# A change to a kernel

A Trainium2 kernel in Tile for eight cores. Each change is traced through the code before it is run; then its result is given, and at the end why.

## The inputs

From the reference program:

~~~python
kernel_name = 'mk_seq_postln_d1_jaxref_r8_1719be'
_drawn_inputs = setup_float32
def setup_float32(seed: int=0):
    np.random.seed(seed)
    _w = jnp.asarray
    def _L0_attn_setup():
        import jax, jax.numpy as jnp
        import numpy as np
        import math
        N_HEADS = 16
        WINDOW_SIZE = 128
        DILATION = 4
        def _sparse_mask(S, window, dilation):
            i = jnp.arange(S)[:, None]
            j = jnp.arange(S)[None, :]
            win = (j <= i) & (j >= i - window + 1)
            base = i - window - dilation
            dil = (j <= base) & (jnp.mod(base - j, dilation) == 0)
            return win | dil
        key = jax.random.key(0)
        k1, k2, k3 = jax.random.split(key, 3)
        B, S, D = (2, 256, 128)
        x = jax.random.normal(k1, (B, S, D), dtype=jnp.float32)
        qkv = 0.01 * jax.random.normal(k2, (3 * D, D), dtype=jnp.float32)
        wo = 0.01 * jax.random.normal(k3, (D, D), dtype=jnp.float32)
        return {'x': x, 'qkv': qkv, 'wo': wo}
    _L0_attn_in = _L0_attn_setup()
    def _L0_ffn_setup():
        import jax, jax.numpy as jnp
        import numpy as np
        NUM_EXPERTS = 8
        TOP_K = 2
        D = 128
        H = 4 * D
        B, S = (4, 256)
        key = jax.random.key(0)
        ks = jax.random.split(key, 8)
        s = 0.02
        return {'x': jax.random.normal(ks[0], (B, S, D), dtype=jnp.float32), 'gate_w': jax.random.normal(ks[1], (NUM_EXPERTS, D), dtype=jnp.float32) * s, 'gate_b': jnp.zeros((NUM_EXPERTS,), dtype=jnp.float32), 'w1': jax.random.normal(ks[2], (NUM_EXPERTS, D, H), dtype=jnp.float32) * s, 'b1': jnp.zeros((NUM_EXPERTS, H), dtype=jnp.float32), 'w2': jax.random.normal(ks[3], (NUM_EXPERTS, H, D), dtype=jnp.float32) * s, 'b2': jnp.zeros((NUM_EXPERTS, D), dtype=jnp.float32)}
    _L0_ffn_in = _L0_ffn_setup()
    _d = {'L0_attn_x': _L0_attn_in['x'], 'L0_attn_qkv': _L0_attn_in['qkv'], 'L0_attn_wo': _L0_attn_in['wo'], 'L0_ffn_gate_w': _L0_ffn_in['gate_w'], 'L0_ffn_gate_b': _L0_ffn_in['gate_b'], 'L0_ffn_w1': _L0_ffn_in['w1'], 'L0_ffn_b1': _L0_ffn_in['b1'], 'L0_ffn_w2': _L0_ffn_in['w2'], 'L0_ffn_b2': _L0_ffn_in['b2']}
    _x0 = _d['L0_attn_x']
    _d['L0_attn_x'] = jax.random.normal(jax.random.fold_in(jax.random.key(0), 1), (8, 512, 128), dtype=_x0.dtype)
    del _x0
    return _d
def setup_float32(seed=0):
    import zlib
    import numpy as np
    out = dict(_drawn_inputs(seed))
    spreads = {'L0_ffn_gate_b': (0.0, 0.1), 'L0_ffn_b1': (0.0, 0.485), 'L0_ffn_b2': (0.0, 0.1)}
    factors = {'L0_attn_qkv': 8.0, 'L0_attn_wo': 8.0}
    for name, (base, spread) in spreads.items():
        noise = np.random.default_rng([zlib.crc32(name.encode()), seed]).standard_normal(out[name].shape)
        drawn = base * np.exp(spread * noise) if base else spread * noise
        out[name] = jnp.asarray(drawn.astype(out[name].dtype))
    for name, factor in factors.items():
        out[name] = (out[name] * factor).astype(out[name].dtype)
    return out
def setup_inputs():
    return {k: jnp.asarray(v).astype(jnp.bfloat16) for k, v in setup_float32(0).items()}
~~~

## The kernel

This version passes the check below. Lines that stand in the diff are not repeated here, as marked.

~~~python
import numpy as np
import ml_dtypes
from concourse import mybir, bass
from concourse.libnrt import (
    PhysicalAddress,
    get_dma_mask_from_physical,
    logical_to_physical_core_id,
)
from concourse.kernels.custom_comms.operand import DstId, remote_transfer
ACT = mybir.ActivationFunctionType
ALU = mybir.AluOpType
BF = mybir.dt.bfloat16
F32 = mybir.dt.float32
I32 = mybir.dt.int32
CORES = [list(range(8))]
INV_SQRT_DH = float(1.0 / np.sqrt(8.0))
EPS = 1e-5
def input_shard_spec():
    return {"L0_attn_x": (("core_a", "core_b", "hbm"), None, None)}
def _consts():
    p = np.arange(128)
    tok = 4 * (p % 32) + p // 32
    kt, qt = tok[:, None], tok[None, :]
# ... lines 24 to 45 stand in the diff
def kernel(tc, ins, outs):
    nc = tc.nc
    cb_np, cf_np = _consts()
    cb_d = nc.inline_tensor(cb_np, name="consts_bf")
    cf_d = nc.inline_tensor(cf_np, name="consts_f")
    x_in = ins["L0_attn_x"]
    out = outs[0]
# ... lines 53 to 301 stand in the diff
~~~

## The check

Each version is built for the chip and then run in the instruction-level simulator with its race detector on. The run must end, and the outputs must be finite and agree with the reference within bounds. A version can fail by a data race, a semaphore race, a deadlock, NaN or inf, wrong values, a read of memory that it has not written, or a refusal by the build. The simulator fills memory that was never written with NaN and refuses most reads of bytes that still belong to an earlier tile. Tile gives a tile its slot at its first write; tiles of one tag take their slots in the order in which the code first writes them, while other ready work may be reordered; a deadlock over slots is found when the kernel is built.

## Change 1, to the kernel above

~~~diff
--- before.py
+++ after.py
@@ -24,22 +24,22 @@
     d = 128 + qt - kt
     off = (d < 128) | ((d >= 132) & (d % 4 == 0))
     diag = qt >= kt
-    res = (p[:, None] // 32) == (p[None, :] // 32)
-    ident = np.eye(128)
-    heads = np.zeros((128, 4))
+    bf = np.concatenate([np.eye(128), off, diag], axis=1).astype(ml_dtypes.bfloat16)
+    cols = np.zeros((128, 8))
     for m in range(4):
-        heads[(p // 8) % 4 == m, m] = 1.0
-    bf = np.concatenate([ident, off, diag, res], axis=1).astype(ml_dtypes.bfloat16)
-    f = np.concatenate([ident, heads], axis=1).astype(np.float32)
-    return bf, f
+        cols[(p // 8) % 4 == m, m] = 1.0
+        cols[p // 32 == m, 4 + m] = 1.0
+    return bf, cols.astype(np.float32)
+ORDER = (1, 3, 2, 0)
+SLOT = {ib: s for s, ib in enumerate(ORDER)}
 def rsqrt(nc, pool, out, v, n):
     half = pool.tile([128, n], F32, name="rs_half", bufs=2)
     t = pool.tile([128, n], F32, name="rs_t", bufs=2)
     ve = pool.tile([128, n], F32, name="rs_ve", bufs=2)
     nc.vector.tensor_scalar(ve[:], v, EPS, None, op0=ALU.add)
-    nc.vector.tensor_scalar(half[:], ve[:], -0.5, None, op0=ALU.mult)
+    nc.vector.tensor_scalar(half[:], v, EPS, -0.5, op0=ALU.add, op1=ALU.mult)
     nc.vector.tensor_scalar(out.bitcast(I32), ve[:].bitcast(I32), -0.5, 1597463007.0, op0=ALU.mult, op1=ALU.add)
-    for _ in range(3):
+    for _ in range(2):
         nc.vector.tensor_tensor(t[:], out, out, op=ALU.mult)
         nc.vector.tensor_tensor(t[:], t[:], half[:], op=ALU.mult)
         nc.vector.scalar_tensor_tensor(out, t[:], 1.5, out, op0=ALU.add, op1=ALU.mult)
@@ -53,249 +53,299 @@
     with (
         tc.sbuf_pool(name="cst", bufs=1) as cst,
         tc.sbuf_pool(name="wk", bufs=2) as wk,
-        tc.psum_pool(name="S", bufs=3) as S,
         tc.psum_pool(name="M", bufs=2) as M,
     ):
         x_sb = cst.tile([128, 4, 128], BF, name="x_sb")
         nc.sync.dma_start(out=x_sb[:], in_=x_in[0].rearrange("(p r) d -> p r d", r=4))
         wq_sb = cst.tile([128, 3, 128], BF, name="wq_sb")
         nc.scalar.dma_start(out=wq_sb[:], in_=ins["L0_attn_qkv"].rearrange("(c p) d -> p c d", p=128))
-        cb = cst.tile([128, 512], BF, name="cb")
-        nc.gpsimd.dma_start(out=cb[:], in_=cb_d[:, :])
-        cf = cst.tile([128, 132], F32, name="cf")
-        nc.sync.dma_start(out=cf[:], in_=cf_d[:, :])
+        cb = cst.tile([128, 384], BF, name="cb")
+        nc.sync.dma_start(out=cb[:], in_=cb_d[:, :])
+        cf = cst.tile([128, 8], F32, name="cf")
+        nc.scalar.dma_start(out=cf[:], in_=cf_d[:, :])
         wo_sb = cst.tile([128, 128], BF, name="wo_sb")
-        nc.scalar.dma_start(out=wo_sb[:], in_=ins["L0_attn_wo"][:, :])
+        nc.sync.dma_start(out=wo_sb[:], in_=ins["L0_attn_wo"][:, :])
         gw_sb = cst.tile([8, 128], BF, name="gw_sb")
         nc.sync.dma_start(out=gw_sb[:], in_=ins["L0_ffn_gate_w"][:, :])
-        gb_sb = cst.tile([8, 1], BF, name="gb_sb")
-        nc.sync.dma_start(out=gb_sb[:], in_=ins["L0_ffn_gate_b"].rearrange("(e o) -> e o", o=1))
+        gb_sb = cst.tile([128, 8], BF, name="gb_sb")
+        nc.sync.dma_start(out=gb_sb[:], in_=ins["L0_ffn_gate_b"].rearrange("(o e) -> o e", o=1).broadcast_to([128, 8]))
         b2_sb = cst.tile([8, 128], BF, name="b2_sb")
         nc.sync.dma_start(out=b2_sb[:], in_=ins["L0_ffn_b2"][:, :])
         w1_sb = cst.tile([128, 8, 512], BF, name="w1_sb")
-        nc.sync.dma_start(out=w1_sb[:], in_=ins["L0_ffn_w1"].rearrange("e d h -> d e h"))
         wl_sb = cst.tile([128, 8, 512], BF, name="wl_sb")
-        nc.sync.dma_start(out=wl_sb[:], in_=ins["L0_ffn_w1"][:, 127:128, :].rearrange("e d h -> d e h").broadcast_to([128, 8, 512]))
         w2_sb = cst.tile([128, 8, 4, 128], BF, name="w2_sb")
+        w1v = ins["L0_ffn_w1"].rearrange("e d h -> d e h")
+        for q in range(2):
+            es = slice(4 * q, 4 * q + 4)
+            nc.sync.dma_start(out=w1_sb[:, es], in_=w1v[:, es, :])
+            nc.sync.dma_start(out=wl_sb[:, es], in_=w1v[127:128, es, :].broadcast_to([128, 4, 512]))
         nc.sync.dma_start(out=w2_sb[:], in_=ins["L0_ffn_w2"].rearrange("e (p c) d -> p e c d", c=4))
-        identb = cb[:, 0:128]
+        ident = cb[:, 0:128]
         m_near = cb[:, 128:384]
-        m_res = cb[:, 384:512].rearrange("p (r n) -> p r n", r=4)
-        identf = cf[:, 0:128]
-        hmask = cf[:, 128:132]
+        hmask = cf[:, 0:4]
+        rmask = cf[:, 4:8]
         v_aug = cst.tile([128, 4, 16, 9], BF, name="v_aug")
-        nc.gpsimd.memset(v_aug[:], 1.0)
+        x1c = cst.tile([128, 4, 128], BF, name="x1c")
+        nc.gpsimd.memset(x1c[:, :, 127:128], 1.0)
+        wglo = cst.tile([128, 136], BF, name="wglo")
+        ones = cst.tile([128, 128], BF, name="ones")
+        nc.gpsimd.memset(ones[:], 1.0)
+        nc.gpsimd.memset(wglo[:], 0.0)
+        nc.gpsimd.memset(v_aug[:, :, :, 8:9], 1.0)
+        wz = cst.tile([128, 2, 4, 4, 4, 4, 8], BF, name="wz")
+        nc.gpsimd.memset(wz[:].rearrange("p a m r g s e -> p (a m r g s e)").bitcast(F32), 0.0)
         wT = cst.tile([128, 3, 128], BF, name="wT")
         tw = M.tile([128, 4, 128], BF, name="m")
         for c in range(3):
-            nc.tensor.transpose(tw[:, c, :], wq_sb[:, c, :], identb)
+            nc.tensor.transpose(tw[:, c, :], wq_sb[:, c, :], ident)
         nc.scalar.copy(wT[:], tw[:, 0:3, :])
         xT = cst.tile([128, 4, 4, 32], BF, name="xT")
         tx = M.tile([128, 4, 4, 32], BF, name="m")
         for r in range(4):
-            nc.tensor.transpose(tx[:, r, :, :].rearrange("d b n -> d (b n)"), x_sb[:, r, :], identb)
+            nc.tensor.transpose(tx[:, r, :, :].rearrange("d b n -> d (b n)"), x_sb[:, r, :], ident)
         nc.vector.tensor_copy(xT[:].rearrange("d b r n -> d r b n"), tx[:])
         xTf = xT[:].rearrange("d b r n -> d (b r n)")
-        qk = S.tile([128, 2, 512], F32, name="s")
-        nc.tensor.matmul(qk[:, 1, :], lhsT=wT[:, 1, :], rhs=xTf, start=True, stop=True)
-        nc.tensor.matmul(qk[:, 0, :], lhsT=wT[:, 0, :], rhs=xTf, start=True, stop=True)
-        vv = S.tile([128, 2, 512], F32, name="s")
-        for j in range(4):
-            nc.tensor.matmul(vv[:, 0, 128 * j:128 * j + 128], lhsT=xTf[:, 128 * j:128 * j + 128], rhs=wT[:, 2, :], start=True, stop=True)
+        for a in range(2):
+            for r in range(4):
+                nc.gpsimd.tensor_copy(wz[:, a, :, r, :, r, :], wT[:, a, :].rearrange("p (g m e) -> p m g e", g=4, m=4))
         qT = cst.tile([128, 512], BF, name="qT")
         kz = cst.tile([128, 4, 512], BF, name="kz")
-        kT = cst.tile([128, 512], BF, name="kT")
-        nc.scalar.copy(qT[:], qk[:, 0, :])
-        nc.vector.tensor_copy(kT[:], qk[:, 1, :])
-        for m in range(4):
-            nc.vector.tensor_scalar(kz[:, m, :], kT[:], hmask[:, m:m + 1], None, op0=ALU.mult)
-        nc.vector.tensor_copy(v_aug[:, :, :, 0:8], vv[:, 0, :].rearrange("p (j h e) -> p j h e", j=4, h=16))
-        woT = cst.tile([128, 128], BF, name="woT")
-        two = M.tile([128, 128], BF, name="m")
-        nc.tensor.transpose(two[:], wo_sb[:], identb)
-        nc.vector.tensor_copy(woT[:], two[:])
-        gwp = cst.tile([8, 128], F32, name="gwp")
-        gwl = cst.tile([8, 1], F32, name="gwl")
-        nc.gpsimd.tensor_copy(gwl[:], gw_sb[:, 127:128])
-        nc.gpsimd.tensor_scalar(gwp[:], gw_sb[:], gwl[:], None, op0=ALU.subtract)
-        nc.gpsimd.tensor_copy(gwp[:, 127:128], gb_sb[:])
-        gwT = cst.tile([128, 8], F32, name="gwT")
-        tg = M.tile([128, 8], F32, name="m")
-        nc.tensor.transpose(tg[:], gwp[:], identf[0:8, 0:8])
-        nc.vector.tensor_copy(gwT[:], tg[:])
+        qr = cst.tile([128, 4, 2, 32], BF, name="qr")
+        ke = cst.tile([128, 4, 2, 4, 32], BF, name="ke")
+        v_res = cst.tile([128, 4, 2, 16, 9], BF, name="v_res")
+        woTg = cst.tile([128, 136], BF, name="woTg")
+        identg = cst.tile([128, 136], BF, name="identg")
+        negG = cst.tile([128, 8], F32, name="negG")
         w1p = cst.tile([128, 8, 512], BF, name="w1p")
         def shift_w1(eng, e):
             eng.tensor_tensor(w1p[:, e, :], w1_sb[:, e, :], wl_sb[:, e, :], op=ALU.subtract)
-        def far_of(ib):
-            return list(range(0, ib - 1))
         x1 = cst.tile([128, 4, 128], F32, name="x1")
-        x1c = cst.tile([128, 4, 128], F32, name="x1c")
-        nc.gpsimd.memset(x1c[:, :, 127:128], 1.0)
         x1T = cst.tile([128, 512], BF, name="x1T")
-        x1Tf = cst.tile([128, 512], F32, name="x1Tf")
-        def attn_tile(ib):
-            pv = M.tile([128, 16, 9], F32, name="m")
-            near = [jb for jb in (ib - 1, ib) if jb >= 0]
-            far = far_of(ib)
-            nn, nf = len(near), len(far)
-            width = 128 * nn + 32 * nf
-            per_bank = 512 // width
-            cols = slice(128 * ib, 128 * ib + 128)
-            units = []
-            for gp in (0, 2):
-                for m0 in range(0, 4, per_bank):
-                    units.append((gp, list(range(m0, m0 + per_bank))))
-            for gp, ms in units:
-                s = S.tile([128, 2, 512], F32, name="s")
-                for mi, m in enumerate(ms):
-                    for bi, jb in enumerate(near):
+        gt = cst.tile([128, 4, 8], F32, name="gt")
+        with tc.psum_pool(name="S", bufs=3) as S:
+            qk = S.tile([128, 2, 512], F32, name="s")
+            for hf in range(2):
+                hs = slice(256 * hf, 256 * hf + 256)
+                nc.tensor.matmul(qk[:, 0, hs], lhsT=wT[:, 0, :], rhs=xTf[:, hs], start=True, stop=True)
+                nc.tensor.matmul(qk[:, 1, hs], lhsT=wT[:, 1, :], rhs=xTf[:, hs], start=True, stop=True)
+            nc.scalar.copy(qT[:, 0:256], qk[:, 0, 0:256])
+            nc.vector.tensor_scalar(kz[:, 0, 0:256], qk[:, 1, 0:256], hmask[:, 0:1], None, op0=ALU.mult)
+            nc.scalar.activation(kz[:, 1, 0:256], qk[:, 1, 0:256], ACT.Copy, scale=hmask[:, 1:2])
+            for m in (2, 3):
+                nc.vector.tensor_scalar(kz[:, m, 0:256], qk[:, 1, 0:256], hmask[:, m:m + 1], None, op0=ALU.mult)
+            vv = S.tile([128, 2, 512], F32, name="s")
+            for j in range(4):
+                nc.tensor.matmul(vv[:, 0, 128 * j:128 * j + 128], lhsT=xTf[:, 128 * j:128 * j + 128], rhs=wT[:, 2, :], start=True, stop=True)
+            nc.vector.tensor_copy(v_aug[:, :, :, 0:8], vv[:, 0, :].rearrange("p (j h e) -> p j h e", j=4, h=16))
+            def prep_far():
+                nc.scalar.copy(qT[:, 256:512], qk[:, 0, 256:512])
+                for m in range(4):
+                    nc.vector.tensor_scalar(kz[:, m, 256:512], qk[:, 1, 256:512], hmask[:, m:m + 1], None, op0=ALU.mult)
+                kp = S.tile([128, 2, 512], F32, name="s")
+                kpv = kp[:].rearrange("p b (m j r n) -> p (b m) j r n", m=2, j=2, r=4)
+                for m in range(4):
+                    for r in range(4):
+                        nc.tensor.matmul(kpv[:, m, :, r, :], lhsT=wz[:, 1, m, r].rearrange("p g s e -> p (g s e)"), rhs=xT[:, 0:2, r, :], start=True, stop=True)
+                nc.vector.tensor_copy(ke[:].rearrange("p m j r n -> p (m j r n)"), kp[:].rearrange("p b c -> p (b c)"))
+                qp = M.tile([128, 4, 2, 32], F32, name="m")
+                for m in range(4):
+                    for r in range(4):
+                        nc.tensor.matmul(qp[:, m], lhsT=wz[:, 0, m, r].rearrange("p g s e -> p (g s e)"), rhs=xT[:, 2:4, r, :], start=(r == 0), stop=(r == 3))
+                nc.vector.tensor_copy(qr[:], qp[:])
+                for r in range(4):
+                    nc.vector.tensor_scalar(v_res[:, r], v_aug[:, 0:2], rmask[:, r:r + 1], None, op0=ALU.mult)
+            def prep_out():
+                two = M.tile([128, 136], BF, name="m")
+                nc.tensor.transpose(two[:, 0:128], wo_sb[:], ident)
+                nc.tensor.transpose(two[:, 128:136], gw_sb[:], ident[0:8, 0:8])
+                nc.vector.tensor_copy(woTg[:, 0:128], two[:, 0:128])
+                nc.vector.tensor_copy(identg[:, 128:136], two[:, 128:136])
+                nc.gpsimd.tensor_copy(identg[:, 0:128], ident)
+                wg = M.tile([128, 2, 8], F32, name="m")
+                nc.tensor.matmul(wg[:, 0, :], lhsT=wo_sb[:], rhs=identg[:, 128:136], start=True, stop=True)
+                nc.tensor.matmul(wg[:, 1, :], lhsT=ones[:], rhs=identg[:, 128:136], start=True, stop=True)
+                nc.vector.tensor_copy(woTg[:, 128:136], wg[:, 0, :])
+                nc.vector.tensor_tensor(wglo[:, 128:136], wg[:, 0, :], woTg[:, 128:136], op=ALU.subtract)
+                nc.vector.tensor_scalar(negG[:], wg[:, 1, :], -1.0, None, op0=ALU.mult)
+            def attn_tile(ib):
+                sl = SLOT[ib]
+                cols = slice(128 * ib, 128 * ib + 128)
+                pv = M.tile([128, 16, 9], F32, name="m")
+                near = [jb for jb in (ib - 1, ib) if jb >= 0]
+                far = list(range(0, ib - 1))
+                nn, nf = len(near), len(far)
+                width = 128 * nn + 32 * nf
+                pb = 512 // width
+                used = pb * width
+                cols = slice(128 * ib, 128 * ib + 128)
+                first = True
+                exs = []
+                for m0 in range(0, 4, pb):
+                    for gp in (0, 2):
+                        ms = list(range(m0, m0 + pb))
+                        s = S.tile([128, 2, 512], F32, name="s")
+                        for mi, m in enumerate(ms):
+                            for bi, jb in enumerate(near):
+                                for g in (0, 1):
+                                    rows = slice(32 * (gp + g), 32 * (gp + g) + 32)
+                                    o = mi * width + 128 * bi
+                                    nc.tensor.matmul(s[:, g, o:o + 128], lhsT=kz[rows, m, 128 * jb:128 * jb + 128], rhs=qT[rows, cols], start=True, stop=True)
+                            for fi, jb in enumerate(far):
+                                for g in (0, 1):
+                                    rows = slice(32 * (gp + g), 32 * (gp + g) + 32)
+                                    o = mi * width + 128 * nn + 32 * fi
+                                    nc.tensor.matmul(s[:, g, o:o + 32], lhsT=ke[rows, m, jb].rearrange("p r n -> p (r n)"), rhs=qr[rows, m, ib - 2, :], start=True, stop=True)
+                        ex = wk.tile([128, 2, 512], BF, name="ex", bufs=12)
+                        nc.scalar.activation(ex[:, :, 0:used], s[:, :, 0:used], ACT.Exp, scale=INV_SQRT_DH)
+                        pn = wk.tile([128, 2, pb, 128 * nn], BF, name=f"pn{nn}{pb}", bufs=4)
+                        mk = m_near[:, 128 * (2 - nn):256]
+                        if pb == 1:
+                            nc.vector.tensor_tensor(pn[:, :, 0, :], ex[:, :, 0:128 * nn], mk[:, None, :].broadcast_to([128, 2, 128 * nn]), op=ALU.mult)
+                        else:
+                            nc.vector.tensor_tensor(
+                                pn[:].rearrange("p g m w -> p (g m) w"), ex[:, :, 0:used].rearrange("p g (m w) -> p (g m) w", m=pb),
+                                mk[:, None, :].broadcast_to([128, 2 * pb, 128 * nn]), op=ALU.mult)
                         for g in (0, 1):
-                            rows = slice(32 * (gp + g), 32 * (gp + g) + 32)
-                            o = mi * width + 128 * bi
-                            nc.tensor.matmul(s[:, g, o:o + 128], lhsT=kz[rows, m, 128 * jb:128 * jb + 128], rhs=qT[rows, cols], start=True, stop=True)
+                            for mi, m in enumerate(ms):
+                                h = 4 * (gp + g) + m
+                                exs.append((h, ex, g))
+                                for bi, jb in enumerate(near):
+                                    last = not far and (m0, gp, g, mi, bi) == (4 - pb, 2, 1, pb - 1, nn - 1)
+                                    nc.tensor.matmul(pv[:, h, :], lhsT=pn[:, g, mi, 128 * bi:128 * bi + 128], rhs=v_aug[:, jb, h, :],
+                                                     start=first, stop=last, skip_group_check=True)
+                                    first = False
+                for k, (h, ex, g) in enumerate(exs if far else []):
                     for fi, jb in enumerate(far):
+                        o = 128 * nn + 32 * fi
                         for r in range(4):
-                            for g in (0, 1):
-                                rows = slice(32 * (gp + g), 32 * (gp + g) + 32)
-                                o = mi * width + 128 * nn + 32 * fi
-                                nc.tensor.matmul(
-                                    s[32 * r:32 * r + 32, g, o:o + 32],
-                                    lhsT=kz[rows, m, 128 * jb + 32 * r:128 * jb + 32 * r + 32],
-                                    rhs=qT[rows, 128 * ib + 32 * r:128 * ib + 32 * r + 32],
-                                    start=True, stop=True, tile_position=(32 * (gp + g), 32 * r))
-                used = per_bank * width
-                ex = wk.tile([128, 2, 512], BF, name="ex", bufs=4)
-                nc.scalar.activation(ex[:, :, 0:used], s[:, :, 0:used], ACT.Exp, scale=INV_SQRT_DH)
-                pn = wk.tile([128, 2, per_bank, 128 * nn], BF, name=f"pn{ib}", bufs=3)
-                exv = ex[:, :, 0:used].rearrange("p g (m w) -> p g m w", m=per_bank)
-                mk = m_near[:, 128 * (2 - nn):256]
-                if per_bank == 1:
-                    nc.vector.tensor_tensor(pn[:, :, 0, :], exv[:, :, 0, 0:128 * nn], mk[:, None, :].broadcast_to([128, 2, 128 * nn]), op=ALU.mult)
-                else:
-                    nc.vector.tensor_tensor(
-                        pn[:].rearrange("p g m w -> p (g m) w"), ex[:, :, 0:used].rearrange("p g (m w) -> p (g m) w", m=per_bank),
-                        mk[:, None, :].broadcast_to([128, 2 * per_bank, 128 * nn]), op=ALU.mult)
-                if nf:
-                    pf = wk.tile([128, nf, 2, 4, 32], BF, name=f"pf{ib}", bufs=3)
-                    for fi in range(nf):
-                        o = 128 * nn + 32 * fi
-                        nc.gpsimd.tensor_tensor(pf[:, fi], ex[:, :, None, o:o + 32].broadcast_to([128, 2, 4, 32]), m_res[:, None].broadcast_to([128, 2, 4, 32]), op=ALU.mult)
-                for g in (0, 1):
-                    for mi, m in enumerate(ms):
-                        h = 4 * (gp + g) + m
-                        parts = [(pn[:, g, mi, 128 * bi:128 * bi + 128], jb) for bi, jb in enumerate(near)]
-                        parts += [(pf[:, fi, g].rearrange("p r n -> p (r n)"), jb) for fi, jb in enumerate(far)]
-                        for k, (lt, jb) in enumerate(parts):
-                            nc.tensor.matmul(pv[:, h, :], lhsT=lt, rhs=v_aug[:, jb, h, :], start=(k == 0), stop=(k == len(parts) - 1))
-            rec = wk.tile([128, 16, 1], F32, name="rec")
-            nc.vector.reciprocal(rec[:], pv[:, :, 8:9])
-            at = wk.tile([128, 16, 8], BF, name="at")
-            nc.vector.tensor_tensor(at[:], pv[:, :, 0:8], rec[:].broadcast_to([128, 16, 8]), op=ALU.mult)
-            ta = M.tile([128, 128], BF, name="m")
-            nc.tensor.transpose(ta[:], at[:].rearrange("p h e -> p (h e)"), identb)
-            aT = wk.tile([128, 128], BF, name="aT")
-            nc.vector.tensor_copy(aT[:], ta[:])
-            u = M.tile([128, 128], F32, name="m")
-            nc.tensor.matmul(u[:], lhsT=xTf[:, cols], rhs=identb, start=True, stop=False)
-            nc.tensor.matmul(u[:], lhsT=aT[:], rhs=woT[:], start=False, stop=True)
-            st = wk.tile([128, 6], F32, name="st")
-            nc.vector.bn_stats(st[:], u[:])
-            mv = wk.tile([128, 2], F32, name="mv")
-            nc.vector.bn_aggr(mv[:], st[:])
-            rstd = wk.tile([128, 1], F32, name="rstd")
-            rsqrt(nc, wk, rstd[:], mv[:, 1:2], 1)
-            nc.vector.tensor_scalar(x1[:, ib, :], u[:], mv[:, 0:1], rstd[:], op0=ALU.subtract, op1=ALU.mult)
-            nc.gpsimd.tensor_copy(x1c[:, ib, 0:127], x1[:, ib, 0:127])
-            t1 = M.tile([128, 128], F32, name="m")
-            nc.tensor.transpose(t1[:], x1c[:, ib, :], identf)
-            nc.vector.tensor_copy(x1T[:, cols], t1[:])
-            nc.vector.tensor_copy(x1Tf[:, cols], t1[:])
-        W = cst.tile([128, 4, 8], F32, name="W")
-        acc = cst.tile([128, 4, 128], F32, name="acc")
-        def gate_pair(a):
-            g = M.tile([128, 2, 8], F32, name="m")
-            for t in range(2):
-                nc.tensor.matmul(g[:, t, :], lhsT=x1Tf[:, 128 * (a + t):128 * (a + t) + 128], rhs=gwT[:], start=True, stop=True)
-            mx = wk.tile([128, 2, 8], F32, name="mx")
-            for t in range(2):
-                nc.vector.max(mx[:, t, :], g[:, t, :])
-            df = wk.tile([128, 2], F32, name="df")
-            nc.vector.tensor_tensor(df[:], mx[:, :, 0], mx[:, :, 1], op=ALU.subtract)
-            th = wk.tile([128, 2], F32, name="th")
-            nc.scalar.activation(th[:], df[:], ACT.Tanh, scale=0.5)
-            wa = wk.tile([128, 2], F32, name="wa")
-            wb = wk.tile([128, 2], F32, name="wb")
-            nc.vector.tensor_scalar(wa[:], th[:], 0.5, 0.5, op0=ALU.mult, op1=ALU.add)
-            nc.vector.tensor_scalar(wb[:], th[:], -0.5, 0.5, op0=ALU.mult, op1=ALU.add)
-            for t in range(2):
-                e1 = wk.tile([128, 8], F32, name="e1")
-                e2 = wk.tile([128, 8], F32, name="e2")
-                nc.vector.tensor_scalar(e1[:], g[:, t, :], mx[:, t, 0:1], wa[:, t:t + 1], op0=ALU.is_equal, op1=ALU.mult)
-                nc.vector.tensor_scalar(e2[:], g[:, t, :], mx[:, t, 1:2], wb[:, t:t + 1], op0=ALU.is_equal, op1=ALU.mult)
+                            nc.tensor.matmul(pv[32 * r:32 * r + 32, h, :], lhsT=ex[:, g, o:o + 32], rhs=v_res[:, r, jb, h, :],
+                                             start=False, stop=(k == 15 and fi == nf - 1), skip_group_check=True, tile_position=(0, 32 * r))
+                return pv
+            def attn_tail(ib, pv):
+                sl = SLOT[ib]
+                cols = slice(128 * ib, 128 * ib + 128)
+                rec = wk.tile([128, 16, 1], F32, name="rec")
+                nc.vector.reciprocal(rec[:], pv[:, :, 8:9])
+                at = wk.tile([128, 16, 8], BF, name="at")
+                nc.vector.tensor_tensor(at[:], pv[:, :, 0:8], rec[:].broadcast_to([128, 16, 8]), op=ALU.mult)
+                ta = M.tile([128, 128], BF, name="m")
+                nc.tensor.transpose(ta[:], at[:].rearrange("p h e -> p (h e)"), ident)
+                aT = wk.tile([128, 128], BF, name="aT")
+                nc.vector.tensor_copy(aT[:], ta[:])
+                u = M.tile([128, 136], F32, name="m")
+                nc.tensor.matmul(u[:], lhsT=xTf[:, cols], rhs=identg[:], start=True, stop=False)
+                nc.tensor.matmul(u[:], lhsT=aT[:], rhs=wglo[:], start=False, stop=False)
+                nc.tensor.matmul(u[:], lhsT=aT[:], rhs=woTg[:], start=False, stop=True)
+                st = wk.tile([128, 6], F32, name="st")
+                nc.vector.bn_stats(st[:], u[:, 0:128])
+                mv = wk.tile([128, 2], F32, name="mv")
+                nc.vector.bn_aggr(mv[:], st[:])
+                rstd = wk.tile([128, 1], F32, name="rstd")
+                rsqrt(nc, wk, rstd[:], mv[:, 1:2], 1)
+                nc.vector.tensor_scalar(x1[:, sl, :], u[:, 0:128], mv[:, 0:1], rstd[:], op0=ALU.subtract, op1=ALU.mult)
+                gu = wk.tile([128, 8], F32, name="gu")
+                nc.vector.scalar_tensor_tensor(gu[:], negG[:], mv[:, 0:1], u[:, 128:136], op0=ALU.mult, op1=ALU.add)
+                nc.vector.scalar_tensor_tensor(gt[:, sl, :], gu[:], rstd[:], gb_sb[:], op0=ALU.mult, op1=ALU.add)
+                nc.gpsimd.tensor_copy(x1c[:, sl, 0:127], x1[:, sl, 0:127])
+                t1 = M.tile([128, 128], BF, name="m")
+                nc.tensor.transpose(t1[:], x1c[:, sl, :], ident)
+                nc.vector.tensor_copy(x1T[:, 128 * sl:128 * sl + 128], t1[:])
+            W = cst.tile([128, 4, 8], F32, name="W")
+            Wb = cst.tile([128, 4, 8], BF, name="Wb")
+            acc = cst.tile([128, 4, 128], F32, name="acc")
+            def gate_pair(a):
+                mx = wk.tile([128, 2, 8], F32, name="mx")
+                for t in range(2):
+                    nc.vector.max(mx[:, t, :], gt[:, a + t, :])
+                df = wk.tile([128, 2], F32, name="df")
+                nc.vector.tensor_tensor(df[:], mx[:, :, 0], mx[:, :, 1], op=ALU.subtract)
+                th = wk.tile([128, 2], F32, name="th")
+                nc.scalar.activation(th[:], df[:], ACT.Tanh, scale=0.5)
+                wa = wk.tile([128, 2], F32, name="wa")
+                wb = wk.tile([128, 2], F32, name="wb")
+                nc.vector.tensor_scalar(wa[:], th[:], 0.5, 0.5, op0=ALU.mult, op1=ALU.add)
+                nc.vector.tensor_scalar(wb[:], th[:], -0.5, 0.5, op0=ALU.mult, op1=ALU.add)
+                e1 = wk.tile([128, 2, 8], F32, name="e1")
+                e2 = wk.tile([128, 2, 8], F32, name="e2")
+                for t in range(2):
+                    nc.vector.tensor_scalar(e1[:, t], gt[:, a + t, :], mx[:, t, 0:1], wa[:, t:t + 1], op0=ALU.is_equal, op1=ALU.mult)
+                    nc.vector.tensor_scalar(e2[:, t], gt[:, a + t, :], mx[:, t, 1:2], wb[:, t:t + 1], op0=ALU.is_equal, op1=ALU.mult)
                 nc.vector.tensor_tensor(e2[:], e2[:], e1[:], op=ALU.add)
-                nc.vector.tensor_scalar(W[:, a + t, :], e2[:], wa[:, t:t + 1], None, op0=ALU.min)
-            wtp = M.tile([8, 256], F32, name="m")
-            for t in range(2):
-                nc.tensor.transpose(wtp[:, 128 * t:128 * t + 128], W[:, a + t, :], identf)
-            wts = wk.tile([8, 256], BF, name="wts")
-            nc.vector.tensor_copy(wts[:], wtp[:])
-            yb = M.tile([128, 2, 128], F32, name="m")
-            for t in range(2):
-                nc.tensor.matmul(yb[:, t, :], lhsT=wts[:, 128 * t:128 * t + 128], rhs=b2_sb[:], start=True, stop=True)
-            nc.vector.tensor_tensor(acc[:, a:a + 2, :], yb[:], x1[:, a:a + 2, :], op=ALU.add)
+                nc.vector.tensor_tensor(W[:, a:a + 2, :], e2[:], wa[:, :, None].broadcast_to([128, 2, 8]), op=ALU.min)
+                nc.gpsimd.tensor_copy(Wb[:, a:a + 2, :], W[:, a:a + 2, :])
+                wtp = M.tile([8, 256], BF, name="m")
+                for t in range(2):
+                    nc.tensor.transpose(wtp[:, 128 * t:128 * t + 128], Wb[:, a + t, :], ident)
+                wts = wk.tile([8, 256], BF, name="wts")
+                nc.vector.tensor_copy(wts[:], wtp[:])
+                yb = M.tile([128, 2, 128], F32, name="m")
+                for t in range(2):
+                    nc.tensor.matmul(yb[:, t, :], lhsT=wts[:, 128 * t:128 * t + 128], rhs=b2_sb[:], start=True, stop=True)
+                nc.vector.tensor_tensor(acc[:, a:a + 2, :], yb[:], x1[:, a:a + 2, :], op=ALU.add)
+            pv = attn_tile(ORDER[0])
+            prep_far()
+            prep_out()
+            attn_tail(ORDER[0], pv)
+            for e in range(8):
+                shift_w1(nc.gpsimd, e)
+            nc.sync.dma_start(out=w1p[127:128, :, :], in_=ins["L0_ffn_b1"].rearrange("(o e) h -> o e h", o=1))
+            attn_tail(ORDER[1], attn_tile(ORDER[1]))
+            gate_pair(0)
+            attn_tail(ORDER[2], attn_tile(ORDER[2]))
+            attn_tail(ORDER[3], attn_tile(ORDER[3]))
         o_sb = cst.tile([128, 4, 128], BF, name="o_sb")
-        def ffn_pair(a):
-            for e in range(8):
-                hp = S.tile([128, 2, 512], F32, name="s")
-                hv = hp[:].rearrange("p b (c t) -> p (b c) t", c=2)
-                for c in range(4):
-                    nc.tensor.matmul(hv[:, c, :], lhsT=w1p[:, e, c::4], rhs=x1T[:, 128 * a:128 * a + 256], start=True, stop=True)
-                hT = wk.tile([128, 4, 256], BF, name="hT", bufs=3)
-                nc.scalar.activation(hT[:].rearrange("p c t -> p (c t)"), hp[:].rearrange("p b n -> p (b n)"), ACT.Gelu)
-                y = M.tile([128, 2, 128], F32, name="m")
-                for t in range(2):
+        with (
+            tc.psum_pool(name="H", bufs=2, reuse_waits="tile") as H,
+            tc.psum_pool(name="Y", bufs=2, reuse_waits="tile") as Y,
+        ):
+            def ffn_pair(a):
+                for e in range(8):
+                    hp = H.tile([128, 2, 512], F32, name="h")
+                    hv = hp[:].rearrange("p b (c t) -> p (b c) t", c=2)
                     for c in range(4):
-                        nc.tensor.matmul(y[:, t, :], lhsT=hT[:, c, 128 * t:128 * t + 128], rhs=w2_sb[:, e, c, :], start=(c == 0), stop=(c == 3))
-                for t in range(2):
-                    nc.vector.scalar_tensor_tensor(acc[:, a + t, :], y[:, t, :], W[:, a + t, e:e + 1], acc[:, a + t, :], op0=ALU.mult, op1=ALU.add)
-            mv = wk.tile([128, 2, 2], F32, name="mv2")
-            for t in range(2):
-                st = wk.tile([128, 6], F32, name="st")
-                nc.vector.bn_stats(st[:], acc[:, a + t, :])
-                nc.vector.bn_aggr(mv[:, t, :], st[:])
-            rstd = wk.tile([128, 2], F32, name="rstd2")
-            rsqrt(nc, wk, rstd[:], mv[:, :, 1], 2)
-            for t in range(2):
-                nc.vector.tensor_scalar(o_sb[:, a + t, :], acc[:, a + t, :], mv[:, t, 0:1], rstd[:, t:t + 1], op0=ALU.subtract, op1=ALU.mult)
-        attn_tile(3)
-        for e in range(4):
-            shift_w1(nc.vector, e)
-        attn_tile(2)
-        for e in range(4, 8):
-            shift_w1(nc.gpsimd, e)
-        nc.sync.dma_start(out=w1p[127:128, :, :], in_=ins["L0_ffn_b1"].rearrange("(o e) h -> o e h", o=1))
-        gate_pair(2)
-        attn_tile(1)
-        attn_tile(0)
-        gate_pair(0)
-        ffn_pair(2)
-        ffn_pair(0)
+                        nc.tensor.matmul(hv[:, c, :], lhsT=w1p[:, e, c::4], rhs=x1T[:, 128 * a:128 * a + 256], start=True, stop=True)
+                    hT = wk.tile([128, 4, 256], BF, name="hT", bufs=3)
+                    nc.scalar.activation(hT[:].rearrange("p c t -> p (c t)"), hp[:].rearrange("p b n -> p (b n)"), ACT.Gelu)
+                    y = Y.tile([128, 2, 128], F32, name="y")
+                    for t in range(2):
+                        for c in range(4):
+                            nc.tensor.matmul(y[:, t, :], lhsT=hT[:, c, 128 * t:128 * t + 128], rhs=w2_sb[:, e, c, :], start=(c == 0), stop=(c == 3))
+                    for t in range(2):
+                        nc.vector.scalar_tensor_tensor(acc[:, a + t, :], y[:, t, :], W[:, a + t, e:e + 1], acc[:, a + t, :], op0=ALU.mult, op1=ALU.add)
+            def ln2_pair(a):
+                mv = wk.tile([128, 2, 2], F32, name="mv2")
+                for t in range(2):
+                    st = wk.tile([128, 6], F32, name="st")
+                    nc.vector.bn_stats(st[:], acc[:, a + t, :])
+                    nc.vector.bn_aggr(mv[:, t, :], st[:])
+                rstd = wk.tile([128, 2], F32, name="rstd2")
+                rsqrt(nc, wk, rstd[:], mv[:, :, 1], 2)
+                for t in range(2):
+                    nc.vector.tensor_scalar(o_sb[:, a + t, :], acc[:, a + t, :], mv[:, t, 0:1], rstd[:, t:t + 1], op0=ALU.subtract, op1=ALU.mult)
+            ffn_pair(0)
+            gate_pair(2)
+            ln2_pair(0)
+            ffn_pair(2)
+            ln2_pair(2)
         rbuf = cst.tile([128, 8, 4, 128], BF, name="rbuf")
-        with tc.collective(replica_groups=CORES, shared_outs=[rbuf[:]], sems=1) as cc:
+        with tc.collective(replica_groups=CORES, shared_outs=[rbuf[:]], sems=2) as cc:
             for arm in tc.SwitchCoreId([mybir.EngineType.Pool, mybir.EngineType.SP], n=256):
                 rank = arm.logical % 8
-                ph0 = logical_to_physical_core_id(arm.logical - rank, arm.node_id_4, trn_type="TRN2")
+                node = arm.node_id_4
+                ph0 = logical_to_physical_core_id(arm.logical - rank, node, trn_type="TRN2")
                 pa = PhysicalAddress.from_phys(ph0)
                 mask = get_dma_mask_from_physical(arm.pa.phys, ph0)
-                cc.remote_dma_fused([remote_transfer(
-                    dst_ids=[DstId(rid=pa.rid, pnc=pa.pnc)], dma_engine_mask=mask,
-                    remote_sem=cc.sems[0].sem, src=o_sb[:], dst=rbuf[:, rank])])
+                for hf in range(2):
+                    cc.remote_dma_fused([remote_transfer(
+                        dst_ids=[DstId(rid=pa.rid, pnc=pa.pnc)], dma_engine_mask=mask,
+                        remote_sem=cc.sems[hf].sem, src=o_sb[:, 2 * hf:2 * hf + 2], dst=rbuf[:, rank, 2 * hf:2 * hf + 2])])
                 if rank == 0:
                     total = sum(bin(get_dma_mask_from_physical(
-                        logical_to_physical_core_id(arm.logical + k, arm.node_id_4, trn_type="TRN2"), ph0)).count("1") for k in range(8))
-                    cc.wait_inc(cc.sems[0], total, acquire=[rbuf[:]])
-                    for ib in range(4):
-                        for r in range(4):
-                            nc.sync.dma_start(
-                                out=out[:, 128 * ib:128 * ib + 128, :].rearrange("b (n r) d -> r n b d", r=4)[r],
-                                in_=rbuf[32 * r:32 * r + 32, :, ib, :])
+                        logical_to_physical_core_id(arm.logical + k, node, trn_type="TRN2"), ph0)).count("1") for k in range(8))
+                    for hf in range(2):
+                        cc.wait_inc(cc.sems[hf], total, acquire=[rbuf[:, :, 2 * hf:2 * hf + 2]])
+                        for ib in ORDER[2 * hf:2 * hf + 2]:
+                            for r in range(4):
+                                nc.sync.dma_start(
+                                    out=out[:, 128 * ib:128 * ib + 128, :].rearrange("b (n r) d -> r n b d", r=4)[r],
+                                    in_=rbuf[32 * r:32 * r + 32, :, SLOT[ib], :])
~~~

### Trace

1. Inventory, in diff order.
 - `_consts`: `cb` is [128,384] (eye, off, diag); `cf` is [128,8] (head mask, residue mask). `ORDER`/`SLOT` are new.
 - `rsqrt`: `half` comes straight from `v`; two Newton steps.
 - Loads: queues change, `gb_sb` is broadcast, w1 loads come in halves.
 - Constants: `wz`, `ones`, `wglo`, `x1c` in BF, `v_aug` column 8.
 - Projections: `qk` in halves, `kz` straight from PSUM.
 - `prep_far`: `ke`, `qr`, `v_res`. `prep_out`: `woTg`, `identg`, `negG`.
 - `attn_tile`: one accumulation group per `pv`; far scores packed by residue. `attn_tail`: gate logits ride in `u`.
 - `gate_pair` reads `gt`; transposes become BF.
 - Pools S, then H and Y with `reuse_waits="tile"`. The collective uses two semaphores.

2. PSUM space. An `s` tile is 2*512*4 = 4096 bytes, two banks; three make 6, plus M's 2 gives 8. S closes before H (2*2 = 4) and Y (2) open; with M that is again 8. It fits exactly.

3. SBUF growth: `ex` 12*2 KiB = 24 KiB, the `pn` tags 8+4+8 = 20 KiB, `wz` 8 KiB, the weight tiles 8 KiB each, `rbuf` 8 KiB. This is far below about 208 KiB.

4. Is `wz` right? Its flat length is 4096 BF, memset as 2048 F32. `wz[:, a, :, r, :, r, :]` is [128,4(m),4(g),8(e)] and the source view is `p m g e`, so shapes match. Column 32g+8r+e holds head 4g+m, and the other s columns stay zero. The copies follow the memset on the same bytes, a dependency Tile tracks.

5. Far scores. For residue r, `kpv[:, m, :, r, :]` holds keys in rows 8r+e of each group, zeros elsewhere. `qp[:, m]` sums r=0..3, so row 8r+e holds the query of residue r at index n. Contracting 32 rows for key (r,n) and column n' leaves k[r,n]·q[r,n'], only the matching residue. `v_res[:, r]` zeroes keys outside partitions 32r..32r+31, so `pv[32 * r:32 * r + 32, h, :]` receives exactly residue r. For `jb = ib-2` the distance is at least 129; equal residues make it a multiple of 4, hence at least 132, so no further mask is needed.

6. Would the many `start=True` in the `kp` banks do harm? Each is a complete single-matmul group, and clearing bits leaves data. `qp` finishes m=0 before m=1 starts in the same bank, so no open partial sum is lost.

7. `pv` accumulation. `first` is True only for the first near matmul, M=128, so all four quadrants of the bank lose their bits. The Trainium skill's PSUM page says a matmul without that flag overwrites where the bit is clear and adds where it is set. Block bi=0 of head h overwrites, bi=1 adds, and far matmuls touch columns already written in their quadrant. Could another head run before the first? Its `pn` comes later from the in-order VectorE, and TensorE completes matmuls in program order; Tile keeps queue order within one tensor. The order of start is therefore kept.

8. Stops. ib=1: width 256, pb=2; the last tuple (2,2,1,1,1) is reached. ib=0: pb=4; (0,2,1,3,0) is reached. ib=2: width 288; ib=3: width 320; both pb=1, with the stop at k=15 and the last fi.

9. Row tiles in `s`: bank g takes only rows 32(gp+g), near and far alike. gp=0 and gp=2 use separate tiles, so no bank of one `s` tile mixes row tiles. Far PV matmuls use full K and column tiles in distinct quadrants.

10. Does `ex` with 12 slots deadlock? ib=3 has 4*2 = 8 units held until the far loop, so 8 ≤ 12. Unwritten columns are not read: the activation covers `used` = 320 and the last read ends at 256+32+32 = 320.

11. M slots. `pv` of tile 1 stays live while `qp`, `two`, `wg` pass. Each is evacuated by VectorE without needing `pv`'s release, so they cycle through the other slot, taken from the free pool. `ta` takes it next; `pv` frees after `at`; `u` and `t1` follow. In S, `qk` stays held through tile 1 and two slots rotate. `prep_far` reads `qk` before `kp` needs more room. No cycle appears.

12. Names before first read. Tile 1 needs `kz[..., 0:256]` and `qT[128:256]`, both written before it; the upper halves are written in `prep_far` before tiles 3 and 2. `woTg`, `identg` and `wglo` are full 136-wide before `u`. `hmask`/`rmask` are the two halves of `cf`.

13. Gate. `u[:,128:136]` = x·gwᵀ + a·(woᵀgwᵀ), the latter in high and low BF parts. `negG` times the mean corrects the sum, then `rstd` scales and `gb_sb` adds. That equals the gate on the normalised row. Two Newton steps from a few percent give about 5e-6, enough.

14. Operand rules. `kz[:, 1]` uses ACT.Copy with a [128,1] scale; the ScalarE page admits pointer operands. GpSimd touches only SBUF, for example `wT`, `ident`, `x1`, `W`. The `gu` operation has one PSUM input. BF transposes pair with BF PSUM tiles at even offsets.

15. Slots. Slots 0,1 are ib 1,3: `gate_pair(0)` runs after both tails, `ffn_pair(0)` after it. `gate_pair(2)` precedes `ffn_pair(2)`, so `acc` is initialised first. The single output mapping `SLOT[ib]` agrees with `ORDER[2 * hf:2 * hf + 2]`.

16. H and Y reuse: `hp` is read by one Gelu, `y` by two VectorE operations; waiting on the earlier tile's accessors covers them. What `reuse_waits="tile"` does inside is not printed.

17. Collective. Each half has its own semaphore, so one half's increments cannot meet the other's wait. `total` sums one mask per rank, matching one transfer per rank per half. The acquired slice `rbuf[:, :, 2 * hf:2 * hf + 2]` covers what the four DMAs per `ib` read, while the second half writes disjoint bytes.

18. Weighing: no failing line was found. The riskiest new access is the `pv` single-group accumulation, closed by `start=first` over all quadrants and the TensorE order; the unseen pool option and the split acquire leave some doubt. A pass is forecast.

Verdict before the run: it passes the check (chance of passing: 77 in 100).

### Result

The version passed the check.

## Why change 1 passed

A near version read memory that it had not written, or went out of bounds:

~~~text
concourse.bass_interp.WorkerFailure: Worker process crashed during simulation: 1 (exit code 1), 2 (exit code 1), 3 (exit code 1), 4 (exit code 1), 5 (exit code 1), 6 (exit code 1), 8 (exit code 1)
Worker 1 raised RuntimeError: Attempt to read data for sbuf tensor identg_163 (id: 30) accessed memory that's uninitialized
(The other workers' errors are in this exception's `raised`, and on stderr.)
~~~

From that version to this one (the hunks that bear on the fault; 3 others are left out):

~~~diff
--- before.py
+++ after.py
@@ -219,4 +221,8 @@
                             nc.tensor.matmul(pv[32 * r:32 * r + 32, h, :], lhsT=ex[:, g, o:o + 32], rhs=v_res[:, r, jb, h, :],
                                              start=False, stop=(k == 15 and fi == nf - 1), skip_group_check=True, tile_position=(0, 32 * r))
+                return pv
+            def attn_tail(ib, pv):
+                sl = SLOT[ib]
+                cols = slice(128 * ib, 128 * ib + 128)
                 rec = wk.tile([128, 16, 1], F32, name="rec")
                 nc.vector.reciprocal(rec[:], pv[:, :, 8:9])
@@ -229,6 +235,6 @@
                 u = M.tile([128, 136], F32, name="m")
                 nc.tensor.matmul(u[:], lhsT=xTf[:, cols], rhs=identg[:], start=True, stop=False)
-                nc.tensor.matmul(u[:, 128:136], lhsT=aT[:], rhs=wglo[:], start=False, stop=False, skip_group_check=True)
-                nc.tensor.matmul(u[:], lhsT=aT[:], rhs=woTg[:], start=False, stop=True, skip_group_check=True)
+                nc.tensor.matmul(u[:], lhsT=aT[:], rhs=wglo[:], start=False, stop=False)
+                nc.tensor.matmul(u[:], lhsT=aT[:], rhs=woTg[:], start=False, stop=True)
                 st = wk.tile([128, 6], F32, name="st")
                 nc.vector.bn_stats(st[:], u[:, 0:128])
@@ -277,14 +283,15 @@
                     nc.tensor.matmul(yb[:, t, :], lhsT=wts[:, 128 * t:128 * t + 128], rhs=b2_sb[:], start=True, stop=True)
                 nc.vector.tensor_tensor(acc[:, a:a + 2, :], yb[:], x1[:, a:a + 2, :], op=ALU.add)
-            attn_tile(ORDER[0])
+            pv = attn_tile(ORDER[0])
             prep_far()
             prep_out()
+            attn_tail(ORDER[0], pv)
             for e in range(8):
                 shift_w1(nc.gpsimd, e)
             nc.sync.dma_start(out=w1p[127:128, :, :], in_=ins["L0_ffn_b1"].rearrange("(o e) h -> o e h", o=1))
-            attn_tile(ORDER[1])
+            attn_tail(ORDER[1], attn_tile(ORDER[1]))
             gate_pair(0)
-            attn_tile(ORDER[2])
-            attn_tile(ORDER[3])
+            attn_tail(ORDER[2], attn_tile(ORDER[2]))
+            attn_tail(ORDER[3], attn_tile(ORDER[3]))
         o_sb = cst.tile([128, 4, 128], BF, name="o_sb")
         with (
~~~

The version could most easily have broken at the gate columns. `u` reads `identg[:]`, `wglo[:]` and `woTg[:]`. `identg` and `woTg` are filled only inside `prep_out()`, and so are the last 8 columns of `wglo`.

In the near version `attn_tile(ORDER[0])` still contained the tail, so the `u` matmul was written before `prep_out()` was called. Its message fits this: a read of `identg_163`, uninitialized. The tile had no writer earlier in the code, so nothing could order the read behind one.

The passing version ends `attn_tile` with `return pv` and calls `attn_tail(ORDER[0], pv)` after `prep_out()`. By then `identg[:, 128:136]` and `identg[:, 0:128]`, together 136 columns, have been written, and `woTg` likewise in its 128 and 8 columns. Tile tracks these as dependencies of the later read. The rule, from the message and the check, is that a matmul's read of a tile that the core fills itself must come after a write of the same bytes in the order of the code.

The near version also added an 8-wide `wglo` into part of `u` with `skip_group_check=True`. The new `wglo` is 136 wide, zeroed by `nc.gpsimd.memset(wglo[:], 0.0)` and filled in its last 8 columns, so all three matmuls cover the same columns. The message says nothing against the narrower form.

The trace in hindsight. Step 12 decided it: "`woTg`, `identg` and `wglo` are full 136-wide before `u`". It names the right order but does not quote the call order that secures it, and step 18 ranks `pv` accumulation as riskiest instead.

Step 7 is false in "Its `pn` comes later from the in-order VectorE" for the other heads of the first unit: in tile 1 one `pn` serves four heads. What keeps the first matmul ahead of those is the TensorE queue order, which the step names next, so its conclusion stands.

Step 16 rested on the unprinted `reuse_waits="tile"`; the run settles that doubt and the split acquire for the simulator. The chip was not run.

To carry over. When the filling of a constant tile moves into a helper called after the first work is traced, check that every reader of that tile is written after the helper's call.
